# A change to a kernel

A Trainium2 kernel in raw Bass. Each change is traced through the code before it is run; then its result is given, and at the end why.

## The inputs

From the reference program:

~~~python
kernel_name = 'mk_metaformer_d4_conv_nchw128_r4_93643e'
~~~

The reference program's inputs, by name, type and shape:

~~~text
x: float32 [8, 32, 16, 16]
L0_conv_Wq: float32 [32, 32]
L0_conv_bq: float32 [32]
L0_conv_Wk: float32 [32, 32]
L0_conv_bk: float32 [32]
L0_conv_Wv: float32 [32, 32]
L0_conv_bv: float32 [32]
L0_ffn_router_w: float32 [32, 8]
L0_ffn_router_b: float32 [8]
L0_ffn_expert_w: float32 [8, 32, 32]
L0_ffn_expert_b: float32 [8, 32]
L1_conv_W: float32 [32, 32, 3, 3]
L1_ffn_gate_w: float32 [16, 32]
L1_ffn_gate_b: float32 [16]
L1_ffn_weight1: float32 [16, 33, 128]
L1_ffn_weight2: float32 [16, 129, 32]
L2_conv_Wv: float32 [32, 32]
L2_conv_bv: float32 [32]
L2_conv_Wom: float32 [32, 108]
L2_conv_bom: float32 [108]
L2_conv_Wo: float32 [32, 32]
L2_conv_gamma: float32 [32]
L2_conv_beta: float32 [32]
L2_conv_Wc: float32 [32, 32]
L2_ffn_router_w: float32 [32, 8]
L2_ffn_router_b: float32 [8]
L2_ffn_expert_w: float32 [8, 32, 32]
L2_ffn_expert_b: float32 [8, 32]
L3_conv_Wk: float32 [32, 32]
L3_conv_bk: float32 [32]
L3_conv_Wq: float32 [32, 32]
L3_conv_bq: float32 [32]
L3_conv_Wv: float32 [32, 32]
L3_conv_bv: float32 [32]
L3_conv_Wu: float32 [32, 32]
L3_conv_bu: float32 [32]
L3_conv_pos_enc: float32 [4, 3969]
L3_ffn_gate_w: float32 [16, 32]
L3_ffn_gate_b: float32 [16]
L3_ffn_weight1: float32 [16, 33, 128]
L3_ffn_weight2: float32 [16, 129, 32]
~~~

## The kernel

This version passes the check below. Parts that the changes do not touch are left out, as marked.

~~~python
import concourse.bass as bass
from concourse import mybir
from contextlib import ExitStack
B, C, HH, WW = 8, 32, 16, 16
NPIX = HH * WW
P = 128
B4 = P // C
NBH = B // B4
NT = B * NPIX // P
F = NT * C
E8 = 8
E16, HID = 16, 128
HEADS, HC = 4, 8
# ... lines 14 to 18 left out
HATS = HXN + HYN
BIG = 1e30
NEG = -3e38
TURNED = 8
TURN_AT = {2: (0,), 5: (1,), 8: (2,)}
ACT_KEYS = (2, 1)
NORM_BANKS = (7, 3, 1, 5, 5, 5, 1, 5)
FILL_BN = 6
FILL_TAIL = 22
FILL_KEYS = (3, 3)
FILL_GATES = 11
# ... lines 30 to 35 stand in the diff
UNITS = [(tap, j) for tap in TAPS for j in range(4)]
ON_DVE = [tap in D_TAPS or (tap == SHARED and j < 2) for tap, j in UNITS]
DVE_UNITS = sum(ON_DVE)
ACT_UNITS = len(UNITS) - DVE_UNITS
DRING, ARING = DVE_UNITS // 2, ACT_UNITS // 2
def columns(spec):
    at, out = 0, {}
    for name, n in spec:
        out[name] = at
        at += n
    return out, at
HEAD = 128 + 4
CST_SPEC = [("ident", 128), ("one", 1), ("eps6", 1), ("eps5", 1), ("zero", 1),
            ("mask", 512), ("floor", 2), ("npad", 2), ("hm", HEADS), ("ones", 512), ("geo", 2 * 3 * KG), ("xg", WW), ("yg", NR),
            ("gmask", 128), ("rep1", 60), ("rep2", 60), ("nrep", 128), ("nhalf", 128), ("avg", 128),
            ("ecmask", B), ("keys", E8), ("dtaps", 9)]
CST, NCST = columns(CST_SPEC)
WA_SPEC = [("q0", 128), ("k0", 128), ("v0", 128), ("bq0", 1), ("bk0", 1), ("bv0", 32)]
WA, NWA = columns(WA_SPEC)
WB_SPEC = [("r0", 32), ("rb0", E8), ("ew0", B4 * 256), ("eb0", 512),
           ("lw", 288), ("wf", 288), ("w9", 9 * 128),
           ("gw0", 256), ("gb0", 1), ("w10", E16 * HID), ("w20", E16 * C), ("b20", E16)]
WB, NWB = columns(WB_SPEC)
# ... lines 59 to 61 left out
WC, NWC = columns(WC_SPEC)
WD_SPEC = [("q1", 128), ("k1", 128), ("v1", 128), ("bq1", 1), ("bk1", 1), ("bv1", 32), ("u1", 128),
           ("bu1", 32), ("rel", 2 * HEADS * NPIX),
           ("gw1", 256), ("gb1", 1), ("w11", E16 * HID), ("w21", E16 * C), ("b21", E16)]
WD, NWD = columns(WD_SPEC)
def metaformer(nc, x_in, cst_in, wa_in, wb_in, wc_in, wd_in, out):
    fp32 = mybir.dt.float32
    ALU, ACT, AX = mybir.AluOpType, mybir.ActivationFunctionType, mybir.AxisListType
    with ExitStack() as ctx:
        widths = {}
        def sb(name, cols, parts=P):
            t = ctx.enter_context(nc.sbuf_tensor(name, [parts, cols], fp32))
            widths[name] = cols
            return t
        def view(t, col, dims, p0=0, n=P):
            if isinstance(t, tuple):
                t, first = t
                col = first + col
            w = t.shape[1]
            return bass.AP(t, p0 * w + col, [[w, n]] + [list(d) for d in dims])
        sem = lambda name: ctx.enter_context(nc.semaphore(name))
        XT, XN, XNC, YC = sb("XT", F), sb("XN", F), sb("XNC", F), sb("YC", F)
        SQ = sb("SQ", F)
        XC = sb("XC", F)
        cst, wa, wb, wc, wd = sb("cst", NCST), sb("wa", NWA), sb("wb", NWB), sb("wc", NWC), sb("wd", NWD)
        s16, mean, var, sd, rstd = (sb(n, NT) for n in ("s16", "mean", "var", "sd", "rstd"))
        QC, VT = sb("QC", HEADS * F), sb("VT", F)
        SM = sb("SM", 3 * 512)
        mx, nm, rs, den, e0 = (sb(n, 64) for n in ("mx", "nm", "rs", "den", "e0"))
        bqh = sb("bqh", HEADS)
        spare = sb("spare", 32)
        LG, EX, KEY, S1, S2, GW = (sb(n, NT * E8) for n in ("LG", "EX", "KEY", "S1", "S2", "GW"))
        PR = sb("PR", 3 * 512)
        Y2 = sb("Y2", F)
        XP, SQP = sb("XP", NBH * PADW * PADW), sb("SQP", NBH * PADW * PADW)
        BX = sb("BX", NBH * PADW * WW)
# ... lines 98 to 103 stand in the diff
        top8 = sb("top8", 8)
        GT = sb("GT", NPIX)
        HB, HT, PA = (QC, 0), (QC, F), (QC, 2 * F)
        OC = sb("OC", P, C)
        OB = sb("OB", B * C)
        c1, c2 = sb("c1", 4), sb("c2", 4)
        base = sb("base", 2 * 3 * KG)
        OM = sb("OM", NT * 3 * KG)
        AM = (BX, 0)
        LXA = sb("LXA", NT * KG * NA)
        VB = sb("VB", B * G * CG * NR)
        DXY, HXY, HXT = (RINGS, 0), (RINGS, 2 * HATS), (RINGS, 4 * HATS)
# ... lines 116 to 124 stand in the diff
        head_s = sem("head_loaded")
        x_in_s, cst_s, wa_s, wb_s, wc_s, wd_s, out_s = (
            sem(n) for n in ("x_loaded", "cst_loaded", "wa_loaded", "wb_loaded", "wc_loaded", "wd_loaded", "stored"))
        dve_chain, pool_set, km_clear = sem("dve_chain"), sem("pool_set"), sem("km_clear")
        x_turned, x_ready = sem("x_turned"), sem("x_ready")
        var_ready, sd_ready, xn_ready, xn_turned, xnc_ready = (
            sem(n) for n in ("var_ready", "sd_ready", "xn_ready", "xn_turned", "xnc_ready"))
        q_done, k_done, v_done, qc_ready, keys_ready, vt_ready, bqh_ready = (
            sem(n) for n in ("q_done", "k_done", "v_done", "qc_ready", "keys_ready", "vt_ready", "bqh_ready"))
        act_keys_ready = sem("act_keys_ready")
# ... lines 135 to 140 stand in the diff
        routed, gate_ready, ex_ready, expert_done, expert_used = (
            sem(n) for n in ("routed", "gate_ready", "ex_ready", "expert_done", "expert_used"))
        halved = sem("halved")
        pa_set, h_turned, ht_ready = sem("pa_set"), sem("h_turned"), sem("ht_ready")
        gw_ready, gw_turned, gwt_ready, bias_done, bias_ready, xt_biased = (
            sem(n) for n in ("gw_ready", "gw_turned", "gwt_ready", "bias_done", "bias_ready", "xt_biased"))
        xp_ready, dsum_ready, box_ready, pool_chain, l2_done, d2_ready, l2_ready, lo_ready, lo_turned = (
            sem(n) for n in ("xp_ready", "dsum_ready", "box_ready", "pool_chain", "l2_done", "d2_ready", "l2_ready",
                             "lo_ready", "lo_turned"))
        d_ready, d_used, a_ready, a_used = (
            sem(n) for n in ("d_ready", "d_used", "a_ready", "a_used"))
        ec_logits, ec_max, ec_exp, g_ready, g_turned, gt_ready, pooled, pa_ready = (
            sem(n) for n in ("ec_logits", "ec_max", "ec_exp", "g_ready", "g_turned", "gt_ready", "pooled", "pa_ready"))
        h_done, h_ready, o_done, oc_ready, oc_turned, ob_ready, ec_out = (
            sem(n) for n in ("h_done", "h_ready", "o_done", "oc_ready", "oc_turned", "ob_ready", "ec_out"))
        om_done, om_used, val_done, val_used, lxa_ready, xw_ready = (
            sem(n) for n in ("om_done", "om_used", "val_done", "val_used", "lxa_ready", "xw_ready"))
        dxy_ready, abs_done, hxy_ready, hym_ready, hx_turned, hxt_ready, prod_done, prod_used = (
            sem(n) for n in ("dxy_ready", "abs_done", "hxy_ready", "hym_ready", "hx_turned", "hxt_ready", "prod_done",
                             "prod_used"))
        paired = sem("paired")
        smp_ready, smp_turned, sc_ready, mean_done, mean_ready, sum_ready, sum_done, cen_ready, sq_ready, sq_done, bn_ready, dc_ready = (
            sem(n) for n in ("smp_ready", "smp_turned", "sc_ready", "mean_done", "mean_ready", "sum_ready", "sum_done", "cen_ready",
                             "sq_ready", "sq_done", "bn_ready", "dc_ready"))
        bnv_ready, bsd_ready, yc_ready, wc_done = (sem(n) for n in ("bnv_ready", "bsd_ready", "yc_ready", "wc_done"))
        fin_turned, fin_ready = sem("fin_turned"), sem("fin_ready")
        block = ctx.enter_context(nc.Block())
        def after(eng, s, value):
            if not isinstance(value, int) or value > 0:
                eng.wait_ge(s, value)
        @block.sync
        def _(sp):
            for bh in range(NBH):
                sp.dma_start(XC[:, bh * NPIX:(bh + 1) * NPIX],
                             x_in[bh * B4:(bh + 1) * B4].rearrange("b c y x -> (b c) (y x)")).then_inc(x_in_s, 16)
            sp.dma_start(cst[:, HEAD:], cst_in[:, HEAD:]).then_inc(cst_s, 16)
            sp.dma_start(wa[:, :], wa_in).then_inc(wa_s, 16)
            sp.dma_start(wb[:, :], wb_in).then_inc(wb_s, 16)
            sp.dma_start(wc[:, :], wc_in).then_inc(wc_s, 16)
            sp.dma_start(wd[:, :], wd_in).then_inc(wd_s, 16)
            for bh in range(NBH):
                sp.wait_ge(fin_ready, bh + 1)
                sp.dma_start(out[bh * B4:(bh + 1) * B4].rearrange("b c y x -> (b c) (y x)"),
                             XC[:, bh * NPIX:(bh + 1) * NPIX]).then_inc(out_s, 16)
            sp.wait_ge(out_s, 16 * NBH)
        @block.gpsimd
        def _(pool):
            def ones_row(turn):
                pool.memset(view(PA, 0, [[1, F]], n=C), 0.0).then_inc(pa_set, 1)
                pool.wait_ge(pa_set, 2 * turn + 1)
                pool.memset(view(PA, 0, [[1, F]], C, 1), 1.0).then_inc(pa_set, 1)
            pool.memset(view(KM, 0, [[1, B * NPIX]]), 0.0).then_inc(km_clear, 1)
# ... lines 193 to 206 left out
            def masked(turn, b, half):
# ... lines 208 to 210 left out
                pool.tensor_tensor(view(HYM, half * HYN, [[NR, KG], [1, NR]]),
                                   view(HXY, half * HATS + HXN, [[NR, KG], [1, NR]]),
                                   view(OM, n * 3 * KG + 2 * KG, [[1, KG], [0, NR]]), ALU.mult).then_inc(hym_ready, 1)
# ... lines 214 to 247 left out
            for turn in range(2):
# ... lines 249 to 251 left out
                def pairs(b, half):
                    n = 2 * b + half
                    pool.wait_ge(prod_used, 9 * (16 * turn + n) + 2 * PAIRS)
                    first, second = (view(PRD, (half * K9 + k) * 288, [[1, PAIRS * 288]]) for k in (0, PAIRS))
# ... lines 256 to 261 left out
                    if ahead >= 1:
                        masked(turn, b + 1, 0)
                    if ahead == 2:
                        distances(turn, b + 2, 0)
                    pairs(b, 1)
                masked(turn, 0, 0)
                distances(turn, 1, 0)
                body(0, 2)
                with pool.Fori(1, B - 2) as b:
                    body(b, 2)
# ... lines 272 to 280 stand in the diff
            tables = [0]
            def table(func):
                act.activation(spare[:, tables[0]:tables[0] + 1], cv("one", 1), func)
                tables[0] += 1
            def norm(n, eps, padded=False, then=None):
                table(ACT.Sqrt)
                for bh in range(NBH):
                    act.wait_ge(var_ready, NBH * n + bh + 1)
                    act.activation(sd[:, 8 * bh:8 * bh + 8], var[:, 8 * bh:8 * bh + 8], ACT.Sqrt, scale=1.0 / C,
                                   bias=cv(eps, 1)).then_inc(sd_ready, 1)
                if padded:
                    act.wait_ge(pool_set, 2)
                for bh in range(NBH):
                    act.wait_ge(xn_turned, NBH * n + bh + 1)
                    src = bank[NORM_BANKS[n] if bh else 0]
                    if padded:
                        ins = act.activation(view(XP, bh * PADW * PADW + PADW + 1, [[PADW, HH], [1, WW]]),
                                             view(src, 0, [[WW, HH], [1, WW]]), ACT.Copy)
                    else:
                        ins = act.activation(XNC[:, bh * NPIX:(bh + 1) * NPIX], src[:, 0:NPIX], ACT.Copy)
# ... lines 301 to 303 left out
            def keys(w, bias, clear):
                act.wait_ge(km_clear, clear)
                act.wait_ge(k_done, clear)
                for bh in range(NBH):
                    for b4 in range(B4 - ACT_KEYS[clear - 1], B4):
                        act.activation(view(KM, (bh * B4 + b4) * NPIX, [[1, NPIX]], C * b4, C),
                                       view(bank[0], bh * NPIX, [[1, NPIX]], C * b4, C), ACT.Identity,
                                       bias=view(w, bias, [[1, 1]], C * b4, C)).then_inc(act_keys_ready, 1)
            def attend(first, steps):
                for s in range(first, first + steps + 4):
                    if s < first + steps:
                        act.wait_ge(nm_ready, s + 1)
                        for j in range(2):
                            u = 2 * (s - first) + j
                            at = (s % 3) * 512 + j * 256
                            ins = act.activation(SM[:, at:at + 256], SM[:, at:at + 256], ACT.Exp, scale=-1.0,
                                                 bias=nm[:, u:u + 1], accum_out=rs[:, u:u + 1])
                        ins.then_inc(p_ready, 1)
                    if s - 4 >= first and s % 4 == 3:
                        gr = s // 4 - 1
                        act.wait_ge(av_done, gr + 1)
                        act.activation(view(YG, (gr - first // 4) * NPIX, [[1, NPIX]]), bank[1 + 2 * (gr % 2)][:, 0:NPIX],
                                       ACT.Copy).then_inc(yg_ready, 1)
            def top2(turn):
                act.wait_ge(gate_ready, turn + 1)
                act.activation(EX[:, :], LG[:, :], ACT.Exp).then_inc(ex_ready, 1)
                act.wait_ge(gw_turned, turn + 1)
                act.activation(GT[:, 0:P], bank[6][:, 0:P], ACT.Copy).then_inc(gwt_ready, 1)
                act.wait_ge(bias_done, turn + 1)
                act.activation(SQ[:, :], bank[7][:, :], ACT.Copy).then_inc(bias_ready, 1)
            def expert_choice(turn):
                act.wait_ge(ec_max, turn + 1)
                act.activation(PB[:, :], MK[:, :], ACT.Exp, bias=nm[:, 0:1], accum_out=rs[:, 0:1]).then_inc(ec_exp, 1)
                table(ACT.Gelu)
                act.wait_ge(g_turned, turn + 1)
                act.activation(GT[:, :], bank[2][:, 0:NPIX], ACT.Copy).then_inc(gt_ready, 1)
                act.wait_ge(pooled, turn + 1)
                act.wait_ge(pa_set, 2 * turn + 1)
                act.activation(view(PA, 0, [[1, B], [C, E16]], n=C), view(bank[3], 0, [[E16, B], [1, E16]], n=C),
                               ACT.Copy).then_inc(pa_ready, 1)
                act.wait_ge(h_done, turn + 1)
                act.activation(view(HB, 0, [[1, F]]), bank[4][:, :], ACT.Gelu).then_inc(h_ready, 1)
                act.wait_ge(h_turned, turn + 1)
                act.activation(view(HT, 0, [[1, F]]), bank[6][:, :], ACT.Copy).then_inc(ht_ready, 1)
# ... lines 348 to 352 left out
            act.wait_ge(q_done, 1)
            act.activation(QC[:, 0:F], bank[1][:, :], ACT.Identity, bias=wa[:, WA["bq0"]:WA["bq0"] + 1]).then_inc(qc_ready, 1)
# ... lines 355 to 357 left out
            act.activation(e0[:, 0:NT], den[:, 0:NT], ACT.Exp).then_inc(pad_ready, 1)
# ... lines 359 to 363 left out
            def distances(i):
                k = 0
                for n, (tap, j) in enumerate(UNITS):
# ... lines 367 to 371 left out
                    act.activation(view(RINGS, slot, [[NPIX, NBH], [WW, HH], [1, WW]]),
                                   view(XP, tap // 3 * PADW + tap % 3, [[PADW * PADW, NBH], [PADW, HH], [1, WW]]),
                                   ACT.Abs, scale=-1.0, bias=view(wb, w_at, [[1, 1]])).then_inc(a_ready, 1)
# ... lines 375 to 389 left out
            def hats(turn, b, half, begun=False):
# ... lines 391 to 397 left out
                act.activation(view(HXY, o, [[1, HATS]]), view(DXY, o, [[1, HATS]]), ACT.Relu, scale=-1.0,
                               bias=cv("one", 1)).then_inc(hxy_ready, 1)
            def turned(turn, b, half):
                n = 2 * b + half
                after(act, prod_done, 9 * (16 * turn + n - 1))
                for g in range(3):
                    act.wait_ge(hx_turned, 3 * (16 * turn + n) + g + 1)
                    o = (half * K9 + 3 * g) * P
                    act.activation(view(HXT, o, [[1, 3 * P]]), bank[(3 * half + g) % 2][:, 0:3 * P], ACT.Copy).then_inc(hxt_ready, 1)
            def deform(turn, src, src_ready, count):
# ... lines 408 to 426 left out
                for half in range(2):
                    turned(turn, B - 1, half)
                act.wait_ge(smp_turned, turn + 1)
                act.activation(YC[:, :], bank[0][:, :], ACT.Copy, accum_out=c2[:, 3:4]).then_inc(sc_ready, 1)
                act.wait_ge(mean_ready, turn + 1)
                act.activation(D2[:, :], bank[1][:, :], ACT.Square, bias=c1[:, 0:1], accum_out=c2[:, 0:1]).then_inc(sq_ready, 1)
# ... lines 433 to 435 left out
                act.wait_ge(bn_ready, turn + 1)
                if turn == 0:
                    act.activation(YC[:, :], ACC[:, :], ACT.Relu, scale=c1[:, 2:3],
                                   bias=wc[:, WC["beta"]:WC["beta"] + 1]).then_inc(dc_ready, 1)
            act.wait_ge(wc_s, 16)
            deform(0, XNC, xnc_ready, 4)
            deform(1, YC, dc_ready, 1)
            norm(5, "eps5", then=ACT.Exp)
            top2(1)
# ... lines 445 to 457 stand in the diff
        def _(dve):
            links = [0]
            def link(ins):
                links[0] += 1
                ins.then_inc(dve_chain, 1)
                dve.wait_ge(dve_chain, links[0])
            def tiles(t, col=0):
                return view(t, col, [[C, NT], [1, C]])
            def per_tile(t):
                return view(t, 0, [[1, NT], [0, C]])
            def norm(n):
                half = NT // 2
                of = lambda t, bh: view(t, bh * NPIX, [[C, half], [1, C]])
                per_tile = lambda t, bh: view(t, bh * half, [[1, half], [0, C]])
                one = lambda t, bh: t[:, bh * half:(bh + 1) * half]
                steps = (lambda bh: dve.tensor_reduce(one(s16, bh), of(XT, bh), AX.X, ALU.add),
                         lambda bh: dve.tensor_scalar(one(mean, bh), one(s16, bh), 1.0 / C, None, ALU.mult),
                         lambda bh: dve.tensor_tensor(of(XN, bh), of(XT, bh), per_tile(mean, bh), ALU.subtract),
                         lambda bh: dve.tensor_tensor(of(SQ, bh), of(XN, bh), of(XN, bh), ALU.mult),
# ... lines 477 to 489 left out
                for bh in range(NBH):
                    dve.wait_ge(sd_ready, NBH * n + bh + 1)
                    link(dve.reciprocal(one(rstd, bh), one(sd, bh)))
                    dve.tensor_tensor(of(XN, bh), of(XN, bh), per_tile(rstd, bh), ALU.mult).then_inc(xn_ready, 1)
                dve.wait_ge(xn_ready, NBH * (n + 1))
            def keys(w, bias, clear):
                dve.wait_ge(km_clear, clear)
                for b in range(B):
                    bh, b4 = divmod(b, B4)
                    if b4 >= B4 - ACT_KEYS[clear - 1]:
                        continue
                    dve.tensor_scalar(view(KM, b * NPIX, [[1, NPIX]], C * b4, C),
                                      view(bank[0], bh * NPIX, [[1, NPIX]], C * b4, C),
                                      view(w, bias, [[1, 1]], C * b4, C), None, ALU.add).then_inc(keys_ready, 1)
            def attend(first, steps, l3):
                for s in range(first, first + steps + 2):
                    if s < first + steps:
                        r = s - first
                        dve.wait_ge(scored, s + 1)
                        after(dve, pt_done, s - 2)
                        for j in range(2):
                            u = 2 * r + j
                            at = (s % 3) * 512 + j * 256
                            if l3:
                                add = view(wd, WD["rel"] + (j * HEADS + r % HEADS) * NPIX, [[1, NPIX]])
                            else:
                                add = cv("mask", NPIX, j * NPIX)
                            start = -NEG if l3 else cv("floor", 1, j)
                            ins = dve.tensor_tensor_reduce(SM[:, at:at + 256], scores_bank[s % 3][:, j * 256:j * 256 + 256],
                                                           add, -1.0, start, ALU.add, ALU.min, nm[:, u:u + 1])
                        ins.then_inc(nm_ready, 1)
                    if s - 2 >= first:
                        dve.wait_ge(pt_done, s - 1)
                        after(dve, av_done, (s - 2) // 4 - 1)
                        dve.tensor_copy(view(PTS, (s - 2) % TURNED * 512, [[1, 512]]),
                                        bank[6 + s % 2][:, :]).then_inc(pts_ready, 1)
            def top2(turn, rb, w):
                by_e = lambda t: view(t, 0, [[E8, NT], [1, E8]])
                one = lambda t: view(t, 0, [[1, NT], [0, E8]])
                keys = view(cst, CST["keys"], [[0, NT], [1, E8]])
# ... lines 530 to 549 left out
                dve.tensor_tensor(by_e(GW), by_e(GW), one(mean), ALU.mult).then_inc(gw_ready, 1)
                dve.wait_ge(gw_ready, turn + 1)
                def weighted(s):
                    dve.wait_ge(expert_done, turn * 8 + s + 1)
                    dve.tensor_tensor(view(PR, (s % 3) * 512, [[256, 2], [E8, C], [1, E8]]),
                                      view(bank[2 + s % 4], 0, [[256, 2], [E8, C], [1, E8]]),
                                      view(GW, (s // 4 * 8 + s % 4) * E8, [[4 * E8, 2], [0, C], [1, E8]]), ALU.mult).then_inc(expert_used, 1)
# ... lines 557 to 566 left out
            def expert_choice(turn, w, at):
# ... lines 568 to 570 left out
                dve.tensor_scalar(nm[:, 0:1], mx[:, 0:1], -1.0, None, ALU.mult).then_inc(ec_max, 1)
# ... lines 572 to 576 left out
                dve.scalar_tensor_tensor(GX[:, :], MK[:, :], 0.0, PB[:, :], ALU.is_lt, ALU.mult).then_inc(g_ready, 1)
                dve.wait_ge(o_done, turn + 1)
                dve.tensor_tensor(view(OC, 0, [[1, E16], [E16, B]], n=C),
                                  view(bank[5], 0, [[B, E16], [1, B]], n=C),
                                  view(w, at["b2"], [[1, E16], [0, B]], n=C), ALU.add).then_inc(oc_ready, 1)
                dve.wait_ge(oc_turned, turn + 1)
                dve.tensor_tensor(view(OB, 0, [[C, B], [1, C]]), view(bank[6], 0, [[0, B], [1, C]]),
                                  view(cst, CST["ecmask"], [[1, B], [0, C]]), ALU.mult).then_inc(ob_ready, 1)
# ... lines 585 to 595 left out
            dve.wait_ge(k_done, 1)
            keys(wa, WA["bk0"], 1)
            dve.wait_ge(v_done, 1)
            dve.tensor_tensor(tiles(VT), tiles(bank[3]), view(wa, WA["bv0"], [[0, NT], [1, C]]), ALU.add)\
               .then_inc(vt_ready, 1)
            attend(0, 8, False)
            dve.wait_ge(p_ready, 8)
            dve.tensor_scalar(den[:, 0:NT], nm[:, 0:NT], 0.0, None, ALU.min).then_inc(pad_asked, 1)
# ... lines 604 to 608 left out
            dve.wait_ge(yg_turned, 1)
# ... lines 610 to 643 left out
            dve.scalar_tensor_tensor(ACC[:, :], ACC[:, :], -1.0, D2[:, :], ALU.mult, ALU.subtract).then_inc(lo_ready, 1)
# ... lines 645 to 655 left out
            def points(turn, bh):
                for half in range(2):
                    dve.wait_ge(om_done, 4 * turn + 2 * bh + half + 1)
                    dve.tensor_tensor(view(OM, (8 * bh + half) * 3 * KG, [[2 * 3 * KG, B4], [1, 3 * KG]]),
                                      view(bank[1 + half], 0, [[3 * KG, B4], [1, 3 * KG]]),
                                      view(base, half * 3 * KG, [[0, B4], [1, 3 * KG]]), ALU.add).then_inc(om_used, 1)
# ... lines 662 to 670 left out
                dve.scalar_tensor_tensor(lxa[1], am, BIG, lx, ALU.mult, ALU.add).then_inc(lxa_ready, 1)
                for n, r0 in enumerate(range(0, NR, 4)):
                    rows = min(4, NR - r0)
                    dve.wait_ge(val_done, 6 * turn + 3 * bh + n + 1)
                    dve.tensor_tensor(view(VB, bh * B4 * 288 + r0, [[1, rows], [NR, P]]),
                                      view(bank[3 + (3 * bh + n) % 2], 0, [[P, rows], [1, P]]),
                                      view(cst, CST["gmask"], [[0, rows], [1, P]]), ALU.mult).then_inc(val_used, 1)
            def sample(turn, b, half, taps=range(K9)):
# ... lines 679 to 682 left out
                for k in taps:
                    idx = 9 * (16 * turn + n) + k
                    dve.wait_ge(prod_done, idx + 1)
                    dve.tensor_tensor(view(PRD, (half * K9 + k) * 288, [[72, G], [NR, CG], [1, NR]]),
                                      view(bank[2 + (9 * half + k) % LOOK], 0, [[72, G], [NR, CG], [1, NR]]),
                                      view(HYM, half * HYN + k * G * NR, [[NR, G], [0, CG], [1, NR]]), ALU.mult).then_inc(prod_used, 1)
# ... lines 689 to 695 left out
            def deform(turn):
# ... lines 697 to 719 left out
                dve.tensor_scalar(c1[:, 0:1], bank[3][:, 0:1], -1.0, None, ALU.mult).then_inc(mean_ready, 1)
# ... lines 721 to 727 left out
                dve.tensor_tensor(c1[:, 2:3], c1[:, 3:4], wc[:, WC["gamma"]:WC["gamma"] + 1], ALU.mult).then_inc(bn_ready, 1)
                dve.wait_ge(bn_ready, turn + 1)
            deform(0)
            deform(1)
            link(dve.tensor_scalar(ACC[:, :], ACC[:, :], c1[:, 2:3], wc[:, WC["beta"]:WC["beta"] + 1], ALU.mult, ALU.add))
            dve.tensor_tensor(YC[:, :], ACC[:, :], XNC[:, :], ALU.add).then_inc(yc_ready, 1)
            dve.wait_ge(wc_done, 1)
            link(dve.tensor_tensor(XT[:, :], XT[:, :], bank[4][:, :], ALU.add))
            norm(5)
            top2(1, WC["rb1"], wc)
            norm(6)
            dve.wait_ge(wd_s, 16)
# ... lines 740 to 757 stand in the diff
            link(dve.tensor_tensor(XT[:, :], XT[:, :], bank[2][:, :], ALU.add))
            norm(7)
            expert_choice(1, wd, {"gb": WD["gb1"], "b2": WD["b21"]})
            for bh in range(NBH):
                dve.wait_ge(fin_turned, bh + 1)
                dve.tensor_copy(XC[:, bh * NPIX:(bh + 1) * NPIX], bank[bh][:, 0:NPIX]).then_inc(fin_ready, 1)
        @block.tensor
        def _(pe):
            def turn4(dst, src, s):
                for g in range(4):
                    ins = pe.transpose(dst[:, g * P:(g + 1) * P], src[:, g * P:(g + 1) * P], ident)
                ins.then_inc(s, 1)
            def keep_warm(bk, count):
                for _ in range(count):
                    pe.matmul(bk[:, 0:P], ident, ident, start=True, stop=True)
            def norm(n):
                keep_warm(bank[NORM_BANKS[n]], FILL[n])
                for bh in range(NBH):
                    pe.wait_ge(xn_ready, NBH * n + bh + 1)
                    for half in range(2):
                        g = 2 * bh + half
                        ins = pe.transpose(bank[NORM_BANKS[n] if bh else 0][:, half * P:(half + 1) * P],
                                           XN[:, g * P:(g + 1) * P], ident)
# ... lines 781 to 795 stand in the diff
                def scores(s):
                    after(pe, nm_ready, s - 2)
                    b, h = image(s)
                    bh, b4 = divmod(b, B4)
                    if b == 0:
                        pe.wait_ge(qc_ready, 1 + h + 1 if l3 else 1)
                    if h == 0:
                        mine = ACT_KEYS[l3]
                        if b4 >= B4 - mine:
                            pe.wait_ge(act_keys_ready, l3 * NBH * ACT_KEYS[0] + bh * mine + b4 - (B4 - mine) + 1)
                        else:
                            pe.wait_ge(keys_ready, l3 * NBH * (B4 - ACT_KEYS[0]) + bh * (B4 - mine) + b4 + 1)
                    for j in range(2):
                        q0 = h * F + bh * NPIX + j * P
                        ins = pe.matmul(scores_bank[s % 3][:, j * 256:j * 256 + 256],
                                        QC[:, q0:q0 + P], view(KM, b * NPIX, [[1, NPIX]]), start=True, stop=True)
                    ins.then_inc(scored, 1)
                def turn(s):
                    pe.wait_ge(p_ready, s + 1)
# ... lines 815 to 820 left out
                def values(gr):
                    pe.wait_ge(pts_ready, 4 * gr + 4)
                    pe.wait_ge(vt_ready, l3 + 1)
# ... lines 824 to 841 left out
            def top2(turn, w, at, nx):
# ... lines 843 to 847 left out
                for s in range(NT // 2):
# ... lines 849 to 856 left out
                    if s == 3:
                        keep_warm(bank[7], FILL_GATES)
                        pe.wait_ge(gw_ready, turn + 1)
                        pe.transpose(bank[6][:, 0:P], GW[:, :], ident).then_inc(gw_turned, 1)
# ... lines 861 to 863 left out
            def expert_choice(turn, w, at, nx):
# ... lines 865 to 884 left out
                for e in range(E16):
                    q, j = divmod(e, 4)
                    ins = pe.matmul(bank[4][C * j:C * (j + 1), q * HID:(q + 1) * HID], view(PA, e * C, [[1, C]], n=C + 1),
                                    w[0:C + 1, at["w1"] + e * HID:at["w1"] + (e + 1) * HID], start=True, stop=True,
                                    skip_group_check=True)
                ins.then_inc(h_done, 1)
                pe.wait_ge(h_ready, turn + 1)
                for q in range(4):
                    ins = pe.transpose(bank[6][:, q * P:(q + 1) * P], view(HB, q * HID, [[1, HID]]), ident)
                ins.then_inc(h_turned, 1)
                pe.wait_ge(ht_ready, turn + 1)
                for e in range(E16):
                    ins = pe.matmul(bank[5][0:C, e * B:(e + 1) * B], w[:, at["w2"] + e * C:at["w2"] + (e + 1) * C],
                                    view(HT, e * C, [[1, B]]), start=True, stop=True)
                ins.then_inc(o_done, 1)
                pe.wait_ge(oc_ready, turn + 1)
                pe.transpose(bank[6][:, 0:C], OC[:, :], cst[0:C, CST["ident"]:CST["ident"] + C]).then_inc(oc_turned, 1)
                pe.wait_ge(ob_ready, turn + 1)
                for g in range(4):
                    bh, half = divmod(g, 2)
                    ins = pe.matmul(bank[7][:, g * P:(g + 1) * P], GX[:, half * P:(half + 1) * P],
                                    OB[:, bh * P:(bh + 1) * P], start=True, stop=True)
                ins.then_inc(ec_out, 1)
            pe.wait_ge(head_s, 16)
            pe.wait_ge(x_in_s, 16 * NBH)
            turn4(bank[0], XC, x_turned)
# ... lines 911 to 917 stand in the diff
                ins = pe.transpose(bank[0][:, g * P:(g + 1) * P], view(YG, g * P, [[1, P]]), ident)
            ins.then_inc(yg_turned, 1)
            norm(1)
            pe.wait_ge(wb_s, 16)
            top2(0, wb, {"r": WB["r0"], "eb": WB["eb0"], "ew": WB["ew0"]}, 2)
            norm(2)
            pe.wait_ge(xp_ready, 1)
            def tap_of(t, tap):
                return view(t, tap // 3 * PADW + tap % 3, [[PADW * PADW, NBH], [PADW, HH], [1, WW]])
            def sums(i):
                kd = ka = 0
                for n, (tap, j) in enumerate(UNITS):
                    if ON_DVE[n]:
                        pe.wait_ge(d_ready, DVE_UNITS * i + kd + 1)
                        slot, rep, used = (kd % DRING) * F, "rep2", d_used
                        kd += 1
                    else:
                        pe.wait_ge(a_ready, ACT_UNITS * i + ka + 1)
                        slot, rep, used = (DRING + ka % ARING) * F, "rep1", a_used
                        ka += 1
                    pe.matmul(bank[2][32 * j:32 * j + 32, :], cv(rep, 32, 28 - 4 * i), RINGS[:, slot:slot + F],
                              start=(i == 0 and tap == TAPS[0]), stop=(i == 7 and tap == TAPS[-1]),
                              skip_group_check=True).then_inc(used, 1)
            def dot(tap):
                pe.matmul(bank[5][:, :], w_(wb, WB["w9"] + tap * P), tap_of(XP, tap), start=(tap == 0), stop=False)
            for i, dots in enumerate(((0,), (1, 2), (3,), (4,), (5, 6), (7,), (8,), ())):
# ... lines 944 to 946 left out
                if i == 6:
                    pe.wait_ge(box_ready, 1)
                    pe.matmul(bank[5][:, :], cv("nhalf", P), YC[:, :], start=False, stop=True).then_inc(l2_done, 1)
                    pe.wait_ge(dsum_ready, 1)
                    pe.matmul(bank[2][:, :], cv("nrep", P), SQ[:, :], start=False, stop=False, skip_group_check=True)
                    pe.matmul(bank[2][0:64, :], cv("nrep", 64), tap_of(XP, SHARED), start=False, stop=False,
                              skip_group_check=True)
# ... lines 954 to 959 left out
            def turn_hats(turn, b, half, groups=range(3)):
                n = 2 * b + half
                pe.wait_ge(hxy_ready, 16 * turn + n + 1)
                for g in groups:
                    after(pe, hxt_ready, 3 * (16 * turn + n) + g - 1)
                    bk = bank[(3 * half + g) % 2]
                    for k in range(3):
                        at = half * HATS + (3 * g + k) * P
# ... lines 968 to 979 left out
            def deform(turn, src):
                n = 0
                for bh in range(NBH):
                    for half in range(2):
                        after(pe, om_used, 4 * turn + 2 * bh + half - 1)
                        g = 2 * bh + half
                        pe.matmul(bank[1 + half][:, 0:B4 * 3 * KG], src[:, g * P:(g + 1) * P],
                                  w_(wc, WC["om"], B4 * 3 * KG), start=True, stop=True).then_inc(om_done, 1)
# ... lines 988 to 1013 left out
                pe.matmul(bank[2][:, 0:1], cv("avg", P), c2[:, 3:4], start=True, stop=True).then_inc(sum_done, 1)
                pe.matmul(bank[1][:, :], w_(wc, WC["wo"]), YC[:, :], start=True, stop=True)
                pe.wait_ge(sum_ready, turn + 1)
                pe.matmul(bank[3][:, 0:1], w_(wc, WC["wo"]), c1[:, 1:2], start=True, stop=True).then_inc(mean_done, 1)
                keep_warm(bank[5], FILL_BN)
                pe.wait_ge(sq_ready, turn + 1)
                pe.matmul(bank[4][:, 0:1], cv("avg", P), c2[:, 0:1], start=True, stop=True).then_inc(sq_done, 1)
                keep_warm(bank[5], FILL_BN)
            pe.wait_ge(xnc_ready, 4)
            deform(0, XNC)
            pe.wait_ge(dc_ready, 1)
            deform(1, YC)
            pe.wait_ge(yc_ready, 1)
            for g in range(4):
                ins = pe.matmul(bank[4][:, g * P:(g + 1) * P], YC[:, g * P:(g + 1) * P], w_(wc, WC["wc"]),
                                start=True, stop=True)
            ins.then_inc(wc_done, 1)
            norm(5)
# ... lines 1032 to 1046 stand in the diff
                                start=True, stop=True)
            ins.then_inc(u_done, 1)
            norm(7)
            expert_choice(1, wd, {"gw": WD["gw1"], "w1": WD["w11"], "w2": WD["w21"]}, 7)
            pe.wait_ge(x_ready, 1)
            for bh in range(NBH):
                for half in range(2):
                    g = 2 * bh + half
                    ins = pe.transpose(bank[bh][:, half * P:(half + 1) * P], XT[:, g * P:(g + 1) * P], ident)
                ins.then_inc(fin_turned, 1)
def _constants(np):
# ... lines 1058 to 1061 left out
    pix = np.arange(NPIX)
    put("ident", np.eye(P))
# ... lines 1064 to 1091 left out
    put("keys", np.tile(E8 - np.arange(E8), (P, 1)))
# ... lines 1093 to 1095 left out
def _layouts(np, a):
# ... lines 1097 to 1128 left out
    wa = pack(WA, NWA, {"q0": blocks(a["L0_conv_Wq"].T), "k0": blocks(a["L0_conv_Wk"].T),
# ... lines 1130 to 1151 left out
    rel = np.zeros((P, 2, HEADS, NPIX), f)
    for half in range(2):
        q = half * P + p
        at = (pix[None] // WW - q[:, None] // WW + HH - 1) * span + pix[None] % WW - q[:, None] % WW + WW - 1
        rel[:, half] = a["L3_conv_pos_enc"][:, at].transpose(1, 0, 2)
    gw, gb, w1, w2, b2 = ec(3)
    wd = pack(WD, NWD, {"q1": blocks(a["L3_conv_Wq"].T), "k1": blocks(a["L3_conv_Wk"].T),
# ... lines 1159 to 1176 left out
~~~

## The check

Each version is built for the chip and then run in the instruction-level simulator with its race detector on. The run must end, and the outputs must be finite and agree with the reference within bounds. A version can fail by a data race, a semaphore race, a deadlock, NaN or inf, wrong values, a read of memory that it has not written, or a refusal by the build. The simulator fills memory that was never written with NaN and refuses most reads of bytes that still belong to an earlier tile.

## Change 1, to the kernel above

~~~diff
--- before.py
+++ after.py
@@ -30,6 +30,8 @@
 FILL, FILL_EC = (18, 23, 40, 20, 12, 22, 40, 22), 16
 LOOK = 6
 PAIRS = 3
+GROUPS3 = 8
+ON_ACT = 2
 SHARED = 7
 D_TAPS, A_TAPS = (0, 2, 4, 6, 8), (1, 3, 5)
 TAPS = (0, 1, 2, SHARED, 4, 3, 6, 5, 8)
@@ -98,6 +100,7 @@
         RINGS = sb("RINGS", (DRING + ARING) * F)
         PTS, YG = (RINGS, 0), (RINGS, TURNED * 512)
         KM = (RINGS, TURNED * 512 + 10 * NPIX)
+        SM3, VM = (RINGS, TURNED * 512), (RINGS, TURNED * 512 + 6 * 512)
         ACC, D2 = sb("ACC", F), sb("D2", F)
         w2s, wsd = sb("w2s", 1), sb("wsd", 1)
         PB, MK, GX = sb("PB", NPIX), sb("MK", NPIX), sb("GX", NPIX)
@@ -116,9 +119,12 @@
         HYM = sb("HYM", 2 * HYN)
         PRD = sb("PRD", 2 * K9 * 288)
         SMT = sb("SMT", F)
-        XW = (PRD, 0)
+        XW, KC, YV = (PRD, 0), (PRD, 0), (PRD, F)
         bank = [ctx.enter_context(nc.psum_tensor(f"bank{i}", [P, 512], fp32)) for i in range(8)]
         scores_bank = (bank[4], bank[5], bank[2])
+        scores3_bank = (bank[0], bank[1], bank[2], bank[3])
+        turned3_bank = (bank[4], bank[5], bank[6])
+        values3_bank = bank[7]
         def cv(name, n, c=0, p0=0, np_=P):
             return cst[p0:p0 + np_, CST[name] + c:CST[name] + c + n]
         ident = cv("ident", 128)
@@ -135,6 +141,9 @@
         scored, nm_ready, p_ready, pt_done, pts_ready, av_done = (
             sem(n) for n in ("scored", "nm_ready", "p_ready", "pt_done", "pts_ready", "av_done"))
         yg_ready, yg_turned = sem("yg_ready"), sem("yg_turned")
+        kc_ready, vm_ready, scored3, nm3_ready, p3_ready, pt3_done, pts3_dve, pts3_act = (
+            sem(n) for n in ("kc_ready", "vm_ready", "scored3", "nm3_ready", "p3_ready", "pt3_done", "pts3_dve", "pts3_act"))
+        av3_done, yv_ready, yv_turned = (sem(n) for n in ("av3_done", "yv_ready", "yv_turned"))
         pad_asked, pad_ready = sem("pad_asked"), sem("pad_ready")
         att_ready, att_turned, attc_ready, u_done = (
             sem(n) for n in ("att_ready", "att_turned", "attc_ready", "u_done"))
@@ -272,9 +281,9 @@
                 body(B - 2, 1)
                 body(B - 1, 0)
             pool.wait_ge(prod_done, 2 * 16 * K9)
-            pool.memset(view(KM, 0, [[1, B * NPIX]]), 0.0).then_inc(km_clear, 1)
+            pool.memset(view(VM, 0, [[1, HEADS * F]]), 0.0).then_inc(km_clear, 1)
             top2(1)
-            pool.wait_ge(scored, 40)
+            pool.wait_ge(scored3, 4 * GROUPS3)
             ones_row(1)
         @block.scalar
         def _(act):
@@ -445,13 +454,34 @@
             norm(6, "eps6", then=ACT.Exp)
             act.wait_ge(q_done, 2)
             act.wait_ge(bqh_ready, 1)
-            for h in range(HEADS):
-                act.activation(QC[:, h * F:(h + 1) * F], bank[1][:, :], ACT.Identity, scale=cv("hm", 1, h),
+            def heads(h):
+                act.activation(QC[:, h * F:(h + 1) * F], bank[7][:, :], ACT.Identity, scale=cv("hm", 1, h),
                                bias=bqh[:, h:h + 1]).then_inc(qc_ready, 1)
-            keys(wd, WD["bk1"], 2)
-            attend(8, 32)
+            def probabilities(s):
+                act.wait_ge(nm3_ready, s + 1)
+                for j in range(2):
+                    u, at = 2 * s + j, s % 6 * 512 + j * 256
+                    ins = act.activation(view(SM3, at, [[1, 256]]), view(SM3, at, [[1, 256]]), ACT.Exp, scale=-1.0,
+                                         bias=nm[:, u:u + 1], accum_out=rs[:, u:u + 1])
+                ins.then_inc(p3_ready, 1)
+            for h in range(3):
+                heads(h)
+            for gr in range(GROUPS3):
+                for i in range(4):
+                    probabilities(4 * gr + i)
+                    if gr == 0 and i == 0:
+                        heads(3)
+                    if gr == 5 and i == 0:
+                        act.wait_ge(av3_done, 4)
+                        act.activation(view(YV, 0, [[1, NPIX]]), values3_bank[:, 0:NPIX], ACT.Copy).then_inc(yv_ready, 1)
+                s = 4 * gr + ON_ACT
+                act.wait_ge(pt3_done, s + 1)
+                after(act, av3_done, gr - 1)
+                act.activation(view(PTS, s % TURNED * 512, [[1, 512]]), turned3_bank[s % 3][:, :], ACT.Copy).then_inc(pts3_act, 1)
+            act.wait_ge(av3_done, 8)
+            act.activation(view(YV, NPIX, [[1, NPIX]]), values3_bank[:, NPIX:F], ACT.Copy).then_inc(yv_ready, 1)
             act.wait_ge(att_turned, 1)
-            act.activation(YC[:, :], bank[0][:, :], ACT.Copy).then_inc(attc_ready, 1)
+            act.activation(YC[:, :], bank[1][:, :], ACT.Copy).then_inc(attc_ready, 1)
             norm(7, "eps5", then=ACT.Exp)
             expert_choice(1)
         @block.vector
@@ -740,18 +770,43 @@
             dve.tensor_scalar(bqh[:, :], cv("hm", HEADS), wd[:, WD["bq1"]:WD["bq1"] + 1], None, ALU.mult)\
                .then_inc(bqh_ready, 1)
             dve.wait_ge(k_done, 2)
-            keys(wd, WD["bk1"], 2)
+            dve.tensor_scalar(view(KC, 0, [[1, F]]), bank[6][:, :], wd[:, WD["bk1"]:WD["bk1"] + 1], None, ALU.add).then_inc(kc_ready, 1)
             dve.wait_ge(v_done, 2)
-            dve.tensor_tensor(tiles(VT), tiles(bank[3]), view(wd, WD["bv1"], [[0, NT], [1, C]]), ALU.add)\
-               .then_inc(vt_ready, 1)
-            attend(8, 32, True)
-            dve.wait_ge(p_ready, 40)
+            dve.wait_ge(km_clear, 2)
+            by_head = lambda t, o, step: view(t, o, [[HC, HEADS], [step, NT], [1, HC]])
+            dve.tensor_tensor(view(VM, 0, [[F + HC, HEADS], [C, NT], [1, HC]]), by_head(bank[5], 0, C),
+                              by_head(wd, WD["bv1"], 0), ALU.add).then_inc(vm_ready, 1)
+            def extremes(s):
+                h, i = s // 4 % HEADS, s % 4
+                dve.wait_ge(scored3, s + 1)
+                after(dve, pt3_done, s - 5)
+                for j in range(2):
+                    u, at = 2 * s + j, s % 6 * 512 + j * 256
+                    ins = dve.tensor_tensor_reduce(view(SM3, at, [[1, 256]]), scores3_bank[i][:, j * 256:j * 256 + 256],
+                                                   view(wd, WD["rel"] + (j * HEADS + h) * NPIX, [[1, NPIX]]),
+                                                   -1.0, -NEG, ALU.add, ALU.min, nm[:, u:u + 1])
+                ins.then_inc(nm3_ready, 1)
+            def weights(s):
+                dve.wait_ge(pt3_done, s + 1)
+                after(dve, av3_done, s // 4 - 1)
+                dve.tensor_copy(view(PTS, s % TURNED * 512, [[1, 512]]), turned3_bank[s % 3][:, :]).then_inc(pts3_dve, 1)
+            for gr in range(GROUPS3):
+                for i in range(4):
+                    extremes(4 * gr + i)
+                if gr:
+                    weights(4 * gr - 1)
+                weights(4 * gr)
+                weights(4 * gr + 1)
+            weights(4 * GROUPS3 - 1)
+            dve.wait_ge(p3_ready, 4 * GROUPS3)
             link(dve.reciprocal(den[:, :], rs[:, :]))
-            dve.wait_ge(yg_turned, 2)
-            for b in range(B):
-                ins = dve.tensor_tensor(view(Y2, (b // B4 * 8 + b % B4) * C, [[B4 * C, 2], [HC, HEADS], [1, HC]]),
-                                        view(bank[4 + b // 2], b % 2 * 256, [[P, 2], [C + HC, HEADS], [1, HC]]),
-                                        view(den, b * 8, [[1, 2], [2, HEADS], [0, HC]]), ALU.mult)
+            dve.wait_ge(yv_turned, 1)
+            for bh in range(NBH):
+                for j in range(2):
+                    at = (2 * bh + j) * P
+                    ins = dve.tensor_tensor(view(Y2, at, [[C, B4], [HC, HEADS], [1, HC]]),
+                                            view(bank[0], at, [[C, B4], [HC, HEADS], [1, HC]]),
+                                            view(den, 32 * bh + j, [[2, B4], [8, HEADS], [0, HC]]), ALU.mult)
             ins.then_inc(att_ready, 1)
             link(dve.tensor_tensor(tiles(XT), tiles(XT), view(wd, WD["bu1"], [[0, NT], [1, C]]), ALU.add))
             dve.wait_ge(u_done, 1)
@@ -781,15 +836,15 @@
                     ins.then_inc(xn_turned, 1)
             def w_(t, at, n=P, p0=0, np_=P):
                 return t[p0:p0 + np_, at:at + n]
-            def project(turn, t, at):
+            def project(turn, t, at, banks, spare_bank):
                 pe.wait_ge(xnc_ready, {0: 1, 1: 6}[turn])
-                pe.matmul(bank[0][:, :], w_(t, at["k"]), XNC[:, :], start=True, stop=True).then_inc(k_done, 1)
-                pe.matmul(bank[1][:, :], w_(t, at["q"]), XNC[:, :], start=True, stop=True).then_inc(q_done, 1)
+                pe.matmul(banks[0][:, :], w_(t, at["k"]), XNC[:, :], start=True, stop=True).then_inc(k_done, 1)
+                pe.matmul(banks[1][:, :], w_(t, at["q"]), XNC[:, :], start=True, stop=True).then_inc(q_done, 1)
                 for g in range(4):
-                    ins = pe.matmul(bank[3][:, g * P:(g + 1) * P], XNC[:, g * P:(g + 1) * P], w_(t, at["v"]),
+                    ins = pe.matmul(banks[2][:, g * P:(g + 1) * P], XNC[:, g * P:(g + 1) * P], w_(t, at["v"]),
                                     start=True, stop=True)
                 ins.then_inc(v_done, 1)
-                keep_warm(bank[6], FILL_KEYS[turn])
+                keep_warm(spare_bank, FILL_KEYS[turn])
             def attend(first, steps, l3):
                 def image(s):
                     return divmod(s - first, HEADS) if l3 else (s - first, 0)
@@ -911,7 +966,7 @@
             norm(0)
             pe.wait_ge(cst_s, 16)
             pe.wait_ge(wa_s, 16)
-            project(0, wa, {"q": WA["q0"], "k": WA["k0"], "v": WA["v0"]})
+            project(0, wa, {"q": WA["q0"], "k": WA["k0"], "v": WA["v0"]}, (bank[0], bank[1], bank[3]), bank[6])
             attend(0, 8, False)
             pe.wait_ge(yg_ready, 2)
             for g in range(4):
@@ -1032,15 +1087,71 @@
             top2(1, wc, {"r": WC["r1"], "eb": WC["eb1"], "ew": WC["ew1"]}, 5)
             norm(6)
             pe.wait_ge(wd_s, 16)
-            project(1, wd, {"q": WD["q1"], "k": WD["k1"], "v": WD["v1"]})
-            attend(8, 32, True)
-            pe.wait_ge(yg_ready, 10)
-            pe.wait_ge(pts_ready, 40)
-            for g in range(16):
-                ins = pe.transpose(bank[4 + g // 4][:, g % 4 * P:(g % 4 + 1) * P], view(YG, g * P, [[1, P]]), ident)
-            ins.then_inc(yg_turned, 1)
+            project(1, wd, {"q": WD["q1"], "k": WD["k1"], "v": WD["v1"]}, (bank[6], bank[7], bank[5]), bank[4])
+            def scores3(gr):
+                bh, h = divmod(gr, HEADS)
+                if bh == 0:
+                    pe.wait_ge(qc_ready, 1 + h + 1)
+                if gr == 0:
+                    pe.wait_ge(kc_ready, 1)
+                for j in range(2):
+                    for i in range(4):
+                        if j == 0:
+                            after(pe, nm3_ready, 4 * (gr - 1) + i + 1)
+                        ins = pe.matmul(scores3_bank[i][:, j * 256:j * 256 + 256],
+                                        view(QC, h * F + bh * NPIX + j * P, [[1, P]], 32 * i, 32),
+                                        view(KC, bh * NPIX, [[1, NPIX]], 32 * i, 32), start=True, stop=True)
+                        if j:
+                            ins.then_inc(scored3, 1)
+            def turn3(s):
+                pe.wait_ge(p3_ready, s + 1)
+                if s == 0:
+                    pe.wait_ge(vm_ready, 1)
+                if s >= 3:
+                    copied = s - 3
+                    gr, i = divmod(copied, 4)
+                    if i == ON_ACT:
+                        pe.wait_ge(pts3_act, gr + 1)
+                    else:
+                        pe.wait_ge(pts3_dve, 3 * gr + i + 1 - (i > ON_ACT))
+                for j in range(2):
+                    for kt in range(2):
+                        ins = pe.transpose(turned3_bank[s % 3][:, (2 * kt + j) * P:(2 * kt + j + 1) * P],
+                                           view(SM3, s % 6 * 512 + (2 * j + kt) * P, [[1, P]]), ident)
+                ins.then_inc(pt3_done, 1)
+            def values3(gr):
+                bh, h = divmod(gr, HEADS)
+                pe.wait_ge(pts3_act, gr + 1)
+                pe.wait_ge(pts3_dve, 3 * gr + 3)
+                if gr == 0:
+                    pe.wait_ge(qc_ready, 1 + HEADS)
+                if gr == HEADS:
+                    pe.wait_ge(yv_ready, 1)
+                for kt in range(2):
+                    for i in range(4):
+                        s = 4 * gr + i
+                        ins = pe.matmul(values3_bank[32 * i:32 * i + 32, bh * NPIX:(bh + 1) * NPIX],
+                                        view(VM, h * F + ((2 * bh + kt) * B4 + i) * C, [[1, C]]),
+                                        view(PTS, s % TURNED * 512 + kt * NPIX, [[1, NPIX]]),
+                                        start=(h == 0 and kt == 0), stop=(h == HEADS - 1 and kt == 1), skip_group_check=True)
+                ins.then_inc(av3_done, 1)
+            scores3(0)
+            for gr in range(GROUPS3):
+                turn3(4 * gr)
+                turn3(4 * gr + 1)
+                if gr + 1 < GROUPS3:
+                    scores3(gr + 1)
+                turn3(4 * gr + 2)
+                if gr:
+                    values3(gr - 1)
+                turn3(4 * gr + 3)
+            values3(GROUPS3 - 1)
+            pe.wait_ge(yv_ready, 2)
+            for g in range(4):
+                ins = pe.transpose(bank[0][:, g * P:(g + 1) * P], view(YV, g * P, [[1, P]]), ident)
+            ins.then_inc(yv_turned, 1)
             pe.wait_ge(att_ready, 1)
-            turn4(bank[0], Y2, att_turned)
+            turn4(bank[1], Y2, att_turned)
             pe.wait_ge(attc_ready, 1)
             for g in range(4):
                 ins = pe.matmul(bank[2][:, g * P:(g + 1) * P], YC[:, g * P:(g + 1) * P], w_(wd, WD["u1"]),
~~~

### Trace

1. Hunks in order.
 - Constants: `GROUPS3 = 8`, `ON_ACT = 2`.
 - Buffers: `SM3` and `VM` in RINGS, `KC` and `YV` in PRD.
 - Banks: scores 0-3, turned 4-6, values 7.
 - Semaphores: eleven new ones.
 - Pool: the second memset moves from KM to VM, and the QC guard becomes `scored3`.
 - ACT: `heads` from bank 7, then `probabilities`, a quarter of the PTS copies, and YV.
 - DVE: KC, VM, `extremes`, `weights`, Y2 from bank 0.
 - PE: `project` takes banks, then `scores3`, `turn3`, `values3`, and the new final transposes.

2. Sizes. NT=16, F=512, B4=4, NBH=2, HEADS=4. UNITS is 36, DVE_UNITS 20+2=22, ACT_UNITS 14, so RINGS holds (11+7)*512 = 9216 columns. SM3 is 4096..7167 and VM is 7168..9215. The VM write `[[F + HC, HEADS], [C, NT], [1, HC]]` ends at 3*520+15*32+7 = 2047, its last column. PRD holds 5184 columns; KC is 0..511 and YV 512..1023. nm, rs and den have 64 columns and u reaches 63. Everything is in bounds.

3. Does the Pool memset of VM hit live deform data? RINGS carries DXY, HXY and HXT, and the memset follows `pool.wait_ge(prod_done, 2 * 16 * K9)`. Every product matmul that reads HXT is then done. Pool's own HXY reads end at column 5903, outside VM's 7168..9215. DVE waits `km_clear, 2` before writing VM and before any SM3 or PTS write, so those come after too.

4. KC is written before that wait, into PRD. The older PRD accesses are DVE's, ACT's XW writes and PE's XW reads (both behind val_done) and Pool's pair sums; the wait on `paired` lies in lines left out. DVE has already consumed the deform results through norm(6), so a missing wait there would be a fault of the passing sums rather than of this write.

5. Banks on entry. `project` now writes k to 6, q to 7, v to 5, warm-up to 4. Their old readers are `GT` and `SQ` copies on ACT and the expert products on DVE, all upstream of norm(6), which feeds `xnc_ready` 6. Next use: turn3(0) writes bank 4 after the warm-up, in PE order. turn3(1) overwrites bank 5 after turn3(0) waited `vm_ready, 1`. turn3(2) overwrites bank 6 after scores3(0) waited `kc_ready, 1`. values3(0) overwrites bank 7 after `qc_ready` 5, being 1 from layer 0 plus four heads. Each is closed.

6. Do the row tiles collide? `scores3` contracts 32 rows at partition 32*i, into bank i. The Trainium skill's TensorE and PSUM pages allow concurrent row tiles but forbid two row tiles in one bank; here each i owns its bank, and j=0, j=1 share the row tile. The increment sits on j=1, and matmuls complete in program order, so scored3 = s+1 covers both halves. Operands are legal: both start at partition 32i and hold 32 rows.

7. Score bank reuse: group gr waits `nm3_ready` 4(gr-1)+i+1 per bank, exactly the reduce of the old contents. SM3 slot reuse: extremes(s) waits `pt3_done, s - 5`, i.e. step s-6 transposed, which itself followed its exp through p3_ready. For s=6 the value is 1, for s=31 it is 26.

8. turn3 counts. DVE copies in order 0,1 | 3,4,5 | 7,8,9 ... 31. For copied=3 the wait is 0+3+1-1=3, the third copy. For copied=4 it is 4; for 19 it is 12+3=15. Total 2+7*3+1=24, equal to values3(7)'s 3*7+3. ACT copies one per group, and gr+1 matches. Each semaphore has one incrementing engine, so no foreign increment meets a wait.

9. PTS slots: s%8, so group gr reuses gr-2. weights waits `av3_done, s // 4 - 1` and ACT waits gr-1, both meaning values3(gr-2) has finished. Correct.

10. Deadlock, middle trip gr=5.
 - PE turn3(20) needs p3 21 and copy 17 (DVE, trip 4). turn3(21) needs copy 18, ACT's last act of trip 4, which needs pt3_done 19 and av3_done 3, both earlier on PE. scores3(6) needs nm3 24.
 - extremes(23) needs pt3_done 18, already past. turn3(22) needs weights(19), issued after extremes(23), needing pt3_done 20 and av3_done 3.
 - values3(4) needs yv_ready 1. ACT gives that after probabilities(20) and av3_done 4, from values3(3) in PE trip 4. Nothing there depends on PE trip 5.
 - turn3(23) needs weights(20): pt3_done 21, av3_done 4, both met.

 First trip: scores3(0) needs qc_ready 2, from the three leading heads; heads(3) comes after probabilities(0), and scores3(3) plus values3(0) are its first consumers. Last: weights(31), pt3_done 32, then values3(7), yv_ready 2, then the transposes. No cycle.

11. Accumulation in bank 7. Start at h=0, kt=0 clears each quadrant's bits; later matmuls add. For bh=1 the start clears the bits of columns 0..255 too, but data stays and nothing adds there again; YV's first half was even copied already. ACT's read is between av3_done 4 and yv_ready 1, so PE is not writing bank 7 meanwhile.

12. Values. VM column ((2bh+kt)*4+i)*C is v's tile layout; only head h's eight channels are nonzero in block h, so the sum places the heads side by side. PTS holds [kt, j, q] from SM3's (2j+kt) blocks: matches. den index 32bh+8h+2i+j equals u = 2(4(4bh+h)+i)+j. rel uses h = s//4%4. Bank 0 after the transposes is [q, (i c)] per g=2bh+j, and Y2 at g*128 is what turn4 and u1 expect. The sign: SM=-(score+rel), nm its minimum, exp(-SM+nm) is right.

13. Tail banks. Bank 0 overwritten after p3_ready 32, so all score reads are over. Bank 1 gets Y2, bank 2 u, and ACT reads bank 1. norm(7)'s warm-up writes bank 5, last used by s=31 and copied before values3(7). Pool's `scored3` 32 is the last QC read, so `ones_row(1)` into PA is safe.

14. The removed waits (scored 40, p_ready 40, yg_ready 10, pts_ready 40, yg_turned 2) have replacements in scored3, p3_ready, yv_ready, the pts3 pair and yv_turned. The riskiest access is ACT's read of bank 7 amid accumulation; `if gr == HEADS: pe.wait_ge(yv_ready, 1)` closes it. No fault found; the forecast is a pass.

Verdict before the run: it passes the check (chance of passing: 87 in 100).

### Result

The version passed the check. It also gave the right result on a Trainium2 chip.

## Why change 1 passed

A near version was refused by the build:

~~~text
AssertionError: ran out of SBUF while allocating tensor PRD (dt.float32[128, 5184]); need 20736B, have 20160B (base=209184, top=229344)
  line 1286, in kernel: metaformer(nc, *args, out)
  line 121, in metaformer: PRD = sb("PRD", 2 * K9 * 288)
  line 75, in sb: t = ctx.enter_context(nc.sbuf_tensor(name, [parts, cols], fp32))
~~~

From that version to this one:

~~~diff
--- before.py
+++ after.py
@@ -102,5 +102,4 @@
         KM = (RINGS, TURNED * 512 + 10 * NPIX)
         SM3, VM = (RINGS, TURNED * 512), (RINGS, TURNED * 512 + 6 * 512)
-        KC, YV = sb("KC", F), sb("YV", F)
         ACC, D2 = sb("ACC", F), sb("D2", F)
         w2s, wsd = sb("w2s", 1), sb("wsd", 1)
@@ -121,5 +120,5 @@
         PRD = sb("PRD", 2 * K9 * 288)
         SMT = sb("SMT", F)
-        XW = (PRD, 0)
+        XW, KC, YV = (PRD, 0), (PRD, 0), (PRD, F)
         bank = [ctx.enter_context(nc.psum_tensor(f"bank{i}", [P, 512], fp32)) for i in range(8)]
         scores_bank = (bank[4], bank[5], bank[2])
@@ -475,5 +474,5 @@
                     if gr == 5 and i == 0:
                         act.wait_ge(av3_done, 4)
-                        act.activation(YV[:, 0:NPIX], values3_bank[:, 0:NPIX], ACT.Copy).then_inc(yv_ready, 1)
+                        act.activation(view(YV, 0, [[1, NPIX]]), values3_bank[:, 0:NPIX], ACT.Copy).then_inc(yv_ready, 1)
                 s = 4 * gr + ON_ACT
                 act.wait_ge(pt3_done, s + 1)
@@ -481,5 +480,5 @@
                 act.activation(view(PTS, s % TURNED * 512, [[1, 512]]), turned3_bank[s % 3][:, :], ACT.Copy).then_inc(pts3_act, 1)
             act.wait_ge(av3_done, 8)
-            act.activation(YV[:, NPIX:F], values3_bank[:, NPIX:F], ACT.Copy).then_inc(yv_ready, 1)
+            act.activation(view(YV, NPIX, [[1, NPIX]]), values3_bank[:, NPIX:F], ACT.Copy).then_inc(yv_ready, 1)
             act.wait_ge(att_turned, 1)
             act.activation(YC[:, :], bank[1][:, :], ACT.Copy).then_inc(attc_ready, 1)
@@ -772,5 +771,5 @@
                .then_inc(bqh_ready, 1)
             dve.wait_ge(k_done, 2)
-            dve.tensor_scalar(KC[:, :], bank[6][:, :], wd[:, WD["bk1"]:WD["bk1"] + 1], None, ALU.add).then_inc(kc_ready, 1)
+            dve.tensor_scalar(view(KC, 0, [[1, F]]), bank[6][:, :], wd[:, WD["bk1"]:WD["bk1"] + 1], None, ALU.add).then_inc(kc_ready, 1)
             dve.wait_ge(v_done, 2)
             dve.wait_ge(km_clear, 2)
@@ -1150,5 +1149,5 @@
             pe.wait_ge(yv_ready, 2)
             for g in range(4):
-                ins = pe.transpose(bank[0][:, g * P:(g + 1) * P], YV[:, g * P:(g + 1) * P], ident)
+                ins = pe.transpose(bank[0][:, g * P:(g + 1) * P], view(YV, g * P, [[1, P]]), ident)
             ins.then_inc(yv_turned, 1)
             pe.wait_ge(att_ready, 1)
~~~

The tightest place is SBUF space. The change needs four new stores: `SM3`, `VM`, `KC` and `YV`. It adds no `sb(...)` call for any of them. `XW, KC, YV = (PRD, 0), (PRD, 0), (PRD, F)` lays two over a buffer that is idle after deform, and `SM3, VM = (RINGS, TURNED * 512), (RINGS, TURNED * 512 + 6 * 512)` lays two over RINGS, ending at its last column.

The near version differs in `KC, YV = sb("KC", F), sb("YV", F)`. Those cost 2 × 512 × 4 = 4096 B per partition. PRD then started at 209184 and needed 20736 B with 20160 B left, 576 B short. Without them PRD starts at 205088 and ends at 225824; `SMT` adds 2048 B and ends at 227872, which is 1472 B under the top of 229344. That limit is taken from the message.

The overlay is safe only if PRD's old accesses are over. The DVE write of `KC` comes after `norm(6)`, and `YV` is written after `act.wait_ge(av3_done, 4)`. Pool's reads of PRD end under `paired`, whose wait stands in lines left out; the run showed no race.

The trace in hindsight. The forecast was right; Step 10 decided it: the waits of trip 5 recount correctly (copy 17 on DVE, 18 on ACT, `pt3_done` 18 for step 23, `av3_done` 3 and 4). Steps 7 to 9 also hold: 2+21+1=24 DVE copies, and step 19 is the 15th. Step 11's hold on bank 7 stands.

Step 2 placed the new buffers inside RINGS and PRD but did not say that this placement is what keeps the kernel within SBUF. Step 14 ranked the bank 7 read as riskiest, while the near version shows space was the closer limit.

Step 4 (`paired`) and step 5 (old bank readers upstream of `norm(6)`) rested partly on left-out lines. The simulator run, with its race detector on, settles both doubts for this version; the right result on the chip agrees with it but does not by itself rule out a race.

To carry over. When a change adds working buffers to a nearly full SBUF, check first whether each new name is a fresh allocation or a view of an existing buffer. For a view, then check that the old buffer's last accesses, writes as well as reads, are done before the first write.
